# A change to a kernel

A Trainium2 kernel in raw Bass for eight cores. Each change is traced through the code before it is run; then its result is given, and at the end why.

## The inputs

From the reference program:

~~~python
kernel_name = 'mk_vit_tower_d4_tok_img256_r4_0267ca'
~~~

The reference program's inputs, by name, type and shape, before any split over the cores:

~~~text
x: float32 [2, 64, 128, 64]
L0_tok_W: float32 [64, 1152]
L0_attn_W: float32 [64, 64]
L0_ffn_gate_w: float32 [64, 16]
L0_ffn_gate_b: float32 [16]
L0_ffn_w1: float32 [16, 64, 128]
L0_ffn_w2: float32 [16, 64, 128]
L0_ffn_w3: float32 [16, 128, 64]
L1_attn_ln1_g: float32 [64]
L1_attn_ln1_b: float32 [64]
L1_attn_qkv_w: float32 [64, 192]
L1_attn_qkv_b: float32 [192]
L1_attn_bias_table: float32 [1023]
L1_attn_scale: float32 []
L1_attn_proj_w: float32 [64, 64]
L1_attn_proj_b: float32 [64]
L1_attn_ln2_g: float32 [64]
L1_attn_ln2_b: float32 [64]
L1_ffn_router_w: float32 [8, 64]
L1_ffn_w1: float32 [8, 64, 64]
L1_ffn_b1: float32 [8, 64]
L1_ffn_w2: float32 [8, 64, 64]
L1_ffn_b2: float32 [8, 64]
L2_attn_Wq: float32 [4, 64, 64]
L2_attn_Wk: float32 [4, 64, 64]
L2_attn_Wv: float32 [4, 64, 64]
L2_attn_Wo: float32 [4, 64, 64]
L2_attn_bo: float32 [4, 64]
L2_attn_ln1_g: float32 [4, 64]
L2_attn_ln1_b: float32 [4, 64]
L2_attn_W1: float32 [4, 64, 256]
L2_attn_b1: float32 [4, 256]
L2_attn_W2: float32 [4, 256, 64]
L2_attn_b2: float32 [4, 64]
L2_attn_ln2_g: float32 [4, 64]
L2_attn_ln2_b: float32 [4, 64]
L2_ffn_router_w1: float32 [64, 32]
L2_ffn_router_b1: float32 [32]
L2_ffn_router_w2: float32 [32, 6]
L2_ffn_router_b2: float32 [6]
L2_ffn_expert_w1: float32 [6, 64, 64]
L2_ffn_expert_b1: float32 [6, 64]
L2_ffn_expert_w2: float32 [6, 64, 64]
L2_ffn_expert_b2: float32 [6, 64]
L2_ffn_expert_w3: float32 [6, 64, 64]
L2_ffn_expert_b3: float32 [6, 64]
L3_attn_WQ: float32 [64, 512]
L3_attn_WK: float32 [64, 512]
L3_attn_WV: float32 [64, 512]
L3_attn_Wout: float32 [512, 64]
L3_attn_bout: float32 [64]
L3_ffn_sW1: float32 [64, 64]
L3_ffn_sb1: float32 [64]
L3_ffn_sW2: float32 [64, 128]
L3_ffn_sb2: float32 [128]
L3_ffn_sW3: float32 [128, 64]
L3_ffn_sb3: float32 [64]
L3_ffn_eW1: float32 [4, 64, 128]
L3_ffn_eb1: float32 [4, 128]
L3_ffn_eW2: float32 [4, 128, 64]
L3_ffn_eb2: float32 [4, 64]
L3_ffn_eW3: float32 [4, 64, 64]
L3_ffn_eb3: float32 [4, 64]
L3_ffn_gW: float32 [64, 4]
L3_ffn_gb: float32 [4]
~~~

## The kernel

This version passes the check below. Parts that the changes do not touch are left out, as marked.

~~~python
from contextlib import ExitStack
import numpy as np
import concourse.bass as bass
from concourse import mybir
F32 = mybir.dt.float32
F32R = mybir.dt.float32r
U32 = mybir.dt.uint32
ACT = mybir.ActivationFunctionType
ALU = mybir.AluOpType
AX = mybir.AxisListType
P = 128
CORES, BATCHES = 8, 2
SHARES = CORES // BATCHES
C, TIME, V = 64, 128, 64
D = 64
PATCH, STRIDE = 16, 8
NPATCH = TIME // STRIDE
N = V * NPATCH
NT = N // P
BANK = 512
# ... lines 21 to 37 left out
class Layout:
# ... lines 39 to 43 left out
    def __getitem__(self, name):
        return slice(*self.at[name])
# ... lines 46 to 130 left out
class Signal:
    def __init__(self, nc, name):
        self.sem, self.base = nc.alloc_semaphore(name), 0
# ... lines 134 to 137 left out
def wide(ap, n):
    return ap.unsqueeze(2).to_broadcast([ap.shape[0], ap.shape[1], n])
def rows_over(ap, n):
    return ap.unsqueeze(1).to_broadcast([ap.shape[0], n, ap.shape[1]])
class Tower:
# ... lines 143 to 149 left out
            name = f"{name}_{self.named[name]}"
        return (ctx or self.ctx).enter_context(self.nc.sbuf_tensor(name, shape, dt))
    def counter(self, name):
        if name not in self.counters:
            self.counters[name] = Signal(self.nc, name)
        return self.counters[name]
    def w(self, name):
        return self.w_full[:, self.full[name]]
    def r(self, name):
        return self.w_row[:, self.row[name]]
    def wait_turned(self, pe):
        first, last = self.counter("ln_xt_copied"), self.counter("ln_xt_last")
        pe.wait_ge(first.sem, first(0))
        pe.wait_ge(last.sem, last(0))
    def wait_weights(self, engine):
        first, second = self.counter("rt_first_kept"), self.counter("rt_second_kept")
        engine.wait_ge(first.sem, first(0))
        engine.wait_ge(second.sem, second(0))
    def keep_warm(self, bank, products):
        for _ in range(products):
            self.nc.tensor.matmul(self.ps[:, bank, :], self.idle[:, 0:P], self.idle[:, :], start=True, stop=True)
# ... lines 171 to 182 stand in the diff
        xs = tw.sb("series", [P, NB, 4, V], ctx=ctx)
        wks = tw.sb("wk_rows", [TAP_ROWS, TAP_SETS * C + PATCH * TAP_FEATURES], ctx=ctx)
        taps = tw.sb("taps", [P, 2, 4, D], ctx=ctx)
        ht = tw.sb("embed_t", [P, V, NPATCH // 2], ctx=ctx)
        attn = tw.early_lay["l0_attn"]
        rest = slice(attn.stop, tw.early_lay.n)
        ident = tw.full["ident"]
        block = tw.block
# ... lines 191 to 210 stand in the diff
            sp.dma_start(tw.w_row[:, :], row.partition_broadcast(P)).then_inc(tw.row_landed, 16)
        @block.scalar
# ... lines 213 to 220 stand in the diff
        @block.tensor
        def _(pe):
            pe.wait_ge(wk_landed, 16)
            width = TAP_FEATURES * PATCH // 2
            for n in range(TAP_SETS):
                for u in range(2):
                    dft = wks[:, TAP_SETS * C + u * width:TAP_SETS * C + (u + 1) * width]
                    bank, c = TAPS + n // 5, n % 5 * width
                    mm = nc.tensor.matmul(ps[64 * u:64 * u + 64, bank, c:c + width],
                                          wks[:, n * C:(n + 1) * C], dft, start=True, stop=True)
# ... lines 231 to 240 stand in the diff
                        first = 2 * NI * b + hh + par
                        mm = nc.tensor.matmul(ps[64 * par:64 * par + 64, b, 0:NI * V], taps[:, hh, s, :],
                                              xs[:, first:first + 2 * NI - 1:2, s, :], start=(k == 0), stop=(k == 7))
# ... lines 244 to 249 stand in the diff
                if vhi % 2:
                    mm.then_inc(turned, 1)
        @block.vector
        def _(dve):
            nc.vector.memset(tw.minus_half[:, :], -0.5)
            nc.vector.memset(h[:, :, :], 0.0).then_inc(idle_made, 1)
            dve.wait_ge(idle_made, 1)
            nc.vector.tensor_copy(tw.idle[:, :], h[:, :, :].rearrange("p t d -> p (t d)")).then_inc(idle_made, 1)
            for n in range(2):
                dve.wait_ge(taps_ready, n + 1)
                j0, nj = 5 * TAP_FEATURES * n, min(5 * TAP_FEATURES, D - 5 * TAP_FEATURES * n)
# ... lines 261 to 266 stand in the diff
        @block.gpsimd
        def _(pool):
            pool.wait_ge(attn_landed, 32)
def await_weights(tw, pool):
    pool.wait_ge(tw.early_landed, 32)
    pool.wait_ge(tw.full_landed, 16)
    pool.wait_ge(tw.row_landed, 16)
class Norm:
    def __init__(self, tw, ctx, tpg=TPG, halves=G, twice=False, kind="ln_"):
        self.tw, self.tpg, self.halves, self.twice, self.begun = tw, tpg, halves, twice, 0
        nt = halves * tpg
        self.moments, self.xc = tw.sb("ln_moments", [P, nt, 3], ctx=ctx), tw.sb("ln_xc", [P, nt, D], ctx=ctx)
        self.rstd = tw.sb("ln_rstd", [P, nt], ctx=ctx)
        self.widened = tw.sb("ln_widened", [P, nt], ctx=ctx)
        self.taken, self.eps_added, self.rooted, self.centred, self.gained, self.normed = (
            tw.counter(kind + n) for n in ("taken", "eps_added", "rooted", "centred", "gained", "normed"))
    def half(self, b):
        return slice(self.tpg * b, self.tpg * (b + 1))
    def begin(self, dve, x):
        self.tile_moments(dve, x, 0, 0)
        self.centre(dve, x, 0, 0)
# ... lines 288 to 300 left out
    def take_rows(self, rows, b):
        nc, first = self.tw.nc, self.tpg * b
        for k in range(self.tpg // 2):
            t = first + 2 * k
            ins = nc.vector.bn_stats(self.moments[:, t:t + 2, :].rearrange("p t s -> p (t s)"),
                                     rows[:, k].rearrange("p r d -> p d r"))
# ... lines 307 to 323 left out
    def centre_rows(self, dve, rows, b, n):
# ... lines 325 to 327 left out
        nc.vector.tensor_tensor(self.by_pair(self.xc[:, t, :]), rows,
                                mean.unsqueeze(3).to_broadcast([P, self.tpg // 2, 2, D]), ALU.subtract)\
# ... lines 330 to 335 left out
    def scale(self, dve, y, b, n, gained=False, copies=None):
# ... lines 337 to 340 left out
        if copies:
            shape = [P, self.tpg, copies, D]
            ins = nc.vector.tensor_tensor(y[:, t], self.xc[:, t, :].unsqueeze(2).to_broadcast(shape),
                                          self.rstd[:, t].unsqueeze(2).unsqueeze(3).to_broadcast(shape), ALU.mult)
# ... lines 345 to 347 left out
    def keep_warm(self, pe, bank, first, products, early=False):
        self.tw.keep_warm(bank, products)
        for s, n in ((self.taken, 1), (self.taken, self.halves), (self.normed, 1))[:2 if early else 3]:
            pe.wait_ge(s.sem, s(first + n))
            self.tw.keep_warm(bank, products)
    def rows(self, dve, x, b_first, wait_rows):
# ... lines 354 to 361 left out
def norm_stage(tw, src, wait_rows, affine=None, keep=None, router=None, load=None, norm=None, warm=3, own=False, idle=1, left=None):
    nc = tw.nc
    turned, xt_copied, xt_last = tw.counter("ln_turned"), tw.counter("ln_xt_copied"), tw.counter("ln_xt_last")
    with ExitStack() as ctx:
        norm = norm or (Norm(tw, ctx, NTO, 1) if own else Norm(tw, ctx))
        H = norm.halves
        COLS = NTO * P if own else TPG // 2 * P
        x = tw.sb("ln_twofold", [P, NTO, 2, D], ctx=ctx) if own else keep if keep is not None else tw.xn
# ... lines 370 to 372 left out
        def pair_of(k):
            if own:
                return x[:, k].rearrange("p a d -> p (a d)")
            return x[:, 2 * k:2 * k + 2, :].rearrange("p t d -> p (t d)")
        if load:
            @block.sync
            def _(sp):
                tile, source, landed = load
                sp.dma_start(tile, source).then_inc(landed, 16)
        @block.vector
        def _(dve):
            norm.rows(dve, src, 0, wait_rows)
            for g in range(H):
                norm.scale(dve, x, g, g, copies=2 if own else None)
            dve.wait_ge(turned.sem, turned(H))
            last, source = tw.xt[:, COLS * (H - 1):COLS * H], tw.ps[:, H - 1, 0:COLS]
            if affine:
                ins = nc.vector.tensor_scalar(last, source, affine[0], affine[1], ALU.mult, ALU.add)
            else:
                ins = nc.vector.tensor_copy(last, source)
# ... lines 393 to 396 left out
        def _(act):
            if router:
                router.load_table(act)
            for g in range(H - 1):
                act.wait_ge(turned.sem, turned(g + 1))
# ... lines 402 to 404 left out
                else:
                    ins = nc.scalar.copy(dst, source)
# ... lines 407 to 415 left out
        def _(pe):
            norm.keep_warm(pe, idle, 0, warm, True)
            for i in range(H):
# ... lines 419 to 423 left out
                mm.then_inc(turned.sem, 1)
            if router is None:
                tw.keep_warm(3, 2)
            if router:
# ... lines 428 to 434 left out
                router.keep_warm(pe, router.warm)
                router.turn(pe)
    norm.passed(H)
    turned.passed(H)
# ... lines 439 to 442 left out
def attention_stage(tw, name, groups, QT, scale, query, keys, value, post, bias_strips, finish, out, beside=None,
                    behind=None, following=None, warm=0, opening=None, filling=5):
    nc, ps = tw.nc, tw.ps
    UG = 2 * QT
# ... lines 447 to 449 left out
    Q = QT * P
# ... lines 451 to 453 left out
        tw.counter(x) for x in ("o_ready", "o_copied", "y_ready", "y_scaled", "inv_ready", "y_added"))
    unscaled = tw.counter("s_unscaled")
    S_BANK, T_BANK, O_BANK = 0, 4, 6
    n_add = 2 if finish != "store" else 0
    with ExitStack() as ctx:
# ... lines 459 to 471 left out
        def rows_of(half):
            return slice(D * half, D * half + D)
        @block.tensor
        def _(pe):
            tw.wait_turned(pe)
            opening.products(pe)
            for i in range(U + 2 * UG + 5):
                if i < U:
                    g, j, nt = parts(i)
                    if i == 2:
                        opening.wait_second(pe)
                        tw.keep_warm(T_BANK, filling)
# ... lines 484 to 490 left out
                    for r in range(2):
                        row = slice(D * r, D * r + D)
# ... lines 493 to 531 left out
            tw.keep_warm(S_BANK, warm)
            if behind:
                behind.keep_warm(pe, S_BANK)
        @block.scalar
        def _(act):
            opening.copies_even(act)
            for i in range(U + 2 * UG + 5):
                opening.keep_even(act, i)
                if 2 <= i < U + 2:
# ... lines 541 to 545 left out
                    nc.scalar.copy(prob_t[:, g % 2, j, :, nt * P + D:(nt + 1) * P],
# ... lines 547 to 558 left out
                if s == 0 and 0 <= g < NG:
# ... lines 560 to 562 left out
                    nc.scalar.copy(o_sb[:, g % 2, :], ps[:, O_BANK + g % 2, 0:Q]).then_inc(o_copied.sem, 1)
        @block.vector
        def _(dve):
            opening.copies_odd(dve)
            for i in range(U + 2 * UG + 5):
# ... lines 568 to 614 left out
                if s == 0 and 0 <= g < NG:
# ... lines 616 to 619 left out
                    rows = ps[:, O_BANK + g % 2, 0:Q].rearrange("p (n e) -> p n e", n=UG)
                    if finish == "store":
                        dve.wait_ge(behind.inverted.sem, behind.inverted(g + 1))
                        for k in range(UG):
                            n, j = divmod(k, 2)
                            ins = nc.vector.scalar_tensor_tensor(
                                out=out(g, j)[:, n, :], in0=rows[:, k], scalar=behind.inverse[:, g, n, j:j + 1],
# ... lines 627 to 635 left out
                    else:
                        nc.vector.tensor_tensor(y_sb[:, g % 2].rearrange("p n j e -> p (n j) e"), rows,
# ... lines 638 to 667 left out
class QueryOpening:
    FIRST, SECOND = 6, 4
    def __init__(self, tw, qt, weights, bias=None):
        self.tw, self.qt, self.weights, self.bias = tw, qt, weights, bias
# ... lines 672 to 674 left out
    def make_queries(self, pe, b):
        tw, cols = self.tw, slice(HALF * b, HALF * (b + 1))
        for r in range(2):
            row = slice(D * r, D * r + D)
# ... lines 679 to 681 left out
    def even_queries(self, act, b):
        cols = slice(HALF * b, HALF * (b + 1))
# ... lines 684 to 722 left out
class KeyOpening(QueryOpening):
# ... lines 724 to 736 left out
    def make_keys(self, pe, b):
        tw, cols = self.tw, slice(HALF * b, HALF * (b + 1))
        for r in range(2):
            row = slice(D * r, D * r + D)
# ... lines 741 to 748 left out
    def copies_even(self, act):
        self.even_queries(act, 0)
        for b in range(G):
            cols = slice(HALF * b, HALF * (b + 1))
# ... lines 753 to 756 left out
    def copies_odd(self, dve):
        self.odd_queries(dve, 0)
        for b in range(G):
            cols = slice(HALF * b, HALF * (b + 1))
# ... lines 761 to 768 left out
    def behind_scores(self, pe, i):
        nc, ps = self.tw.nc, self.tw.ps
        if i == 0:
            for r in range(2):
                row = slice(D * r, D * r + D)
# ... lines 774 to 792 left out
    def keep_odd(self, dve, i):
        nc, ps = self.tw.nc, self.tw.ps
        if i == 1:
            dve.wait_ge(self.folded.sem, self.folded(1))
            nc.vector.tensor_scalar(self.columns[:, :], ps[0:D, self.SHIFT, 0:1].to_broadcast([D, P]), self.value_bias[0:D],
# ... lines 798 to 814 left out
class HeadOpening(QueryOpening):
# ... lines 816 to 823 left out
    def make_queries(self, pe, b):
        tw = self.tw
        for m in range(self.PER):
            for r in range(2):
                row = slice(D * r, D * r + D)
# ... lines 829 to 834 left out
    def even_queries(self, act, b):
        act.wait_ge(self.q_made.sem, self.q_made(b + 1))
        self.tw.nc.scalar.copy(*self.heads(b, 0)).then_inc(self.q_even.sem, 1)
# ... lines 838 to 840 left out
    def behind_scores(self, pe, i):
        if i == 0:
            for k in range(HEADS // 2):
                for r in range(2):
                    row = slice(D * r, D * r + D)
# ... lines 846 to 853 left out
    def block(self, r):
        row = slice(D * r, D * r + D)
        return self.post[row, :, row], self.tw.ps[row, self.POST, 0:HEADS // 2 * D].rearrange("p (k d) -> p k d", d=D)
    def keep_even(self, act, i):
        if i == 1:
            act.wait_ge(self.cleared.sem, self.cleared(1))
            act.wait_ge(self.folded.sem, self.folded(1))
            self.tw.nc.scalar.copy(*self.block(0)).then_inc(self.post_even.sem, 1)
# ... lines 862 to 872 left out
class Router:
    def __init__(self, tw, experts, gate, bias, second_softmax, selectors, ups, next_func, hidden=None, own=False,
                 paired=False, warm=()):
        self.paired, self.warm = paired, warm
        self.tw, self.E, self.gate, self.bias, self.second = tw, experts, gate, bias, second_softmax
        self.selectors, self.ups, self.next_func, self.hidden = selectors, ups, next_func, hidden
        self.own, self.halves, self.tpg = own, 1 if own else G, NTO if own else TPG
        self.nt, self.w = self.halves * self.tpg, self.tpg * P // (2 if paired else 1)
        self.made, self.step, self.ex, self.turned, self.cleared = (
# ... lines 882 to 890 left out
    def place(self, ctx):
        tw, E, nt = self.tw, self.E, self.nt
# ... lines 893 to 902 left out
        self.share = tw.sb("rt_share", [P, nt], ctx=ctx)
# ... lines 904 to 906 left out
        self.both = tw.sb("rt_both", [P, nt, E], ctx=ctx)
# ... lines 908 to 912 left out
    def parts(self, b, k):
        t = slice(self.tpg * b, self.tpg * (b + 1))
# ... lines 915 to 918 left out
        tw, E = self.tw, self.E
# ... lines 920 to 924 left out
    def score(self, pe, g):
        nc, tw, E = self.tw.nc, self.tw, self.E
        if self.hidden:
            cols = slice(g * HALF, (g + 1) * HALF)
            for r in range(2):
                row = slice(D * r, D * r + D)
# ... lines 931 to 942 left out
        else:
            for t in range(self.tpg):
                r, row = t % 2, slice(D * (t % 2), D * (t % 2) + D)
                c = t * P if self.own else g * HALF + t // 2 * P
# ... lines 947 to 951 left out
    def keep_warm(self, pe, steps):
        for step in steps:
            pe.wait_ge(self.step.sem, self.after(step, self.halves - 1))
            self.tw.keep_warm(4, 1)
    def turn(self, pe):
        nc, tw = self.tw.nc, self.tw
        pe.wait_ge(self.cleared.sem, self.cleared(3))
        for g in range(self.halves):
            pe.wait_ge(self.step.sem, self.after(self.LAST, g))
            n = self.tpg // 2 if self.paired else self.tpg
            for k in range(n):
                both = self.cp[:, n * g + k]
                rows = both.rearrange("p r a e -> p (r a e)") if self.paired else both.rearrange("p a e -> p (a e)")
                mm = nc.tensor.transpose(tw.ps[:, self.TURN + g, k * P:(k + 1) * P], rows, tw.w("ident"))
            mm.then_inc(self.turned.sem, 1)
    def exponentials(self, act):
        nc, tw = self.tw.nc, self.tw
        def half(b):
            return slice(self.tpg * b, self.tpg * (b + 1))
# ... lines 971 to 982 left out
        at, source = (self.SHARE, self.share) if self.second else (self.GAP, self.gap)
# ... lines 984 to 987 left out
        for g in range(1, self.halves, 2):
            act.wait_ge(self.turned.sem, self.turned(g + 1))
            nc.scalar.copy(tw.ct[:, self.w * g:self.w * g + self.w], tw.ps[:, self.TURN + g, 0:self.w])\
# ... lines 991 to 1001 left out
    def choose(self, dve):
        nc, tw, E = self.tw.nc, self.tw, self.E
        def half(b):
            return slice(self.tpg * b, self.tpg * (b + 1))
        def tiles(b):
            return range(self.tpg * b, self.tpg * (b + 1))
        lg, top, idx, idf, wt, hit, c2, both = (self.lg, self.top, self.idx, self.idf, self.wt, self.hit, self.c2,
                                                self.both)
# ... lines 1010 to 1017 left out
        for b in range(self.halves):
# ... lines 1019 to 1021 left out
            else:
                bias = self.bias.unsqueeze(1).unsqueeze(1).to_broadcast([P, self.tpg // 2, 2, E])
# ... lines 1024 to 1046 left out
        if self.second:
# ... lines 1048 to 1053 left out
            for b in range(self.halves):
                wait_step(b, 7)
                done(b, nc.vector.scalar_tensor_tensor(out=self.share[:, half(b)], in0=self.ebelow[:, half(b), E],
# ... lines 1057 to 1090 left out
        for g in range(0, self.halves, 2):
            dve.wait_ge(self.turned.sem, self.turned(g + 1))
            nc.vector.tensor_copy(tw.ct[:, self.w * g:self.w * g + self.w], tw.ps[:, self.TURN + g, 0:self.w])\
                .then_inc(self.first_kept.sem, 1)
    def passed(self):
# ... lines 1096 to 1099 left out
        self.turned.passed(self.halves)
# ... lines 1101 to 1105 left out
BY_PRODUCT = 3
class SwigluUps:
    def __init__(self, tw, ctx):
        self.tw, self.ahead, self.buffers = tw, 4, 6
# ... lines 1110 to 1112 left out
        self.xs = tw.sb("x0_xs", [P, 2, BANK], ctx=ctx)
# ... lines 1114 to 1123 left out
    def product_pair(self, name, e, bank, tokens, made):
        nc, tw = self.tw.nc, self.tw
        first = tw.early_lay[name].start + e * H0
        for r in range(2):
            row = slice(D * r, D * r + D)
# ... lines 1129 to 1132 left out
        earlier = e - 1 if e < self.ahead else e
# ... lines 1134 to 1136 left out
    def weighted_products(self, pe, e):
# ... lines 1138 to 1140 left out
        self.product_pair("l0_w2", e, self.second_bank(e), self.xs[:, e % 2, :], self.up2)
# ... lines 1142 to 1154 left out
class PairUps:
    def __init__(self, tw, ctx, pairs, w1, b1, func, second=None):
        self.tw, self.pairs, self.w1, self.b1, self.func, self.second = tw, pairs, w1, b1, func, second
# ... lines 1158 to 1177 left out
    def products(self, pe, u):
        nc, tw, apart = self.tw.nc, self.tw, 1 if self.second else 2
        if u >= apart:
            pe.wait_ge(self.act1.sem, self.act1(u - apart + 1))
        for r in range(2):
            row = slice(D * r, D * r + D)
# ... lines 1184 to 1190 left out
        nc, tw = self.tw.nc, self.tw
# ... lines 1192 to 1204 left out
        self.tw, self.pairs, self.w1, self.b1, self.func, self.shared = tw, pairs, w1, b1, func, shared
# ... lines 1206 to 1222 left out
        nc, tw = self.tw.nc, self.tw
# ... lines 1224 to 1239 left out
def sums_out(tw, act, yt, down, downs, y_copied):
    act.wait_ge(down.sem, down(downs))
    for b in range(G):
        cols = slice(TPG // 2 * P * b, TPG // 2 * P * (b + 1))
        tw.nc.scalar.copy(yt[:, cols], tw.ps[:, 6, cols]).then_inc(y_copied.sem, 1)
def swiglu_experts_stage(tw, h, ups, later, strips, following):
    nc, ps = tw.nc, tw.ps
    up, up2, silu, scaled, hid_ready, silus, xs = ups.up, ups.up2, ups.silu, ups.scaled, ups.hid_ready, ups.silus, ups.xs
# ... lines 1248 to 1251 left out
    IDLE = 2
    weights_out = nc.alloc_semaphore("x0_weights_out")
    pairs_landed = {k: nc.alloc_semaphore(f"x0_landed{k}") for k in range(BY_PRODUCT // 2, E0 // 2)}
    with ExitStack() as ctx:
        rows = tw.sb("x0_rows", [P, E0 - BY_PRODUCT, BANK], ctx=ctx)
# ... lines 1257 to 1260 left out
        def _(sp):
            tw.wait_weights(sp)
            sp.dma_start(tw.spread_rows, tw.ct[:, :]).then_inc(weights_out, 16)
            sp.wait_ge(weights_out, 16)
# ... lines 1265 to 1269 left out
            for raw, src in later:
                for half in range(2):
                    sp.dma_start(raw[64 * half:64 * half + 64, :], src).then_inc(tw.later_landed, 16)
            sp.dma_start(strips[0][:, :, :], strips[1]).then_inc(tw.strips_landed, 16)
# ... lines 1274 to 1314 left out
        def _(dve):
            def weight_tokens(e):
# ... lines 1317 to 1324 left out
                nc.vector.tensor_tensor(xs[:, e % 2, :], tw.xt[:, :], weights, ALU.mult).then_inc(scaled.sem, 1)
# ... lines 1326 to 1350 left out
def pair_experts_stage(tw, h, ups, w3, b3, extra, following):
    nc, ps = tw.nc, tw.ps
# ... lines 1353 to 1358 left out
    IDLE = 1
    with ExitStack() as ctx:
# ... lines 1361 to 1364 left out
        def _(pe):
# ... lines 1366 to 1426 left out
            tw.keep_warm(IDLE, 6)
# ... lines 1428 to 1465 left out
def own_experts_stage(tw, h, ups, mid, w3, b3, extra):
    nc, ps = tw.nc, tw.ps
# ... lines 1468 to 1473 left out
    with ExitStack() as ctx:
# ... lines 1475 to 1481 left out
        def _(pe):
            tw.wait_weights(pe)
            for i in range(U + 4):
# ... lines 1485 to 1501 left out
                last = i - 2
                if 0 <= last < U and (last % 2 == 1 or last == U - 1):
                    pe.wait_ge(hid_ready.sem, hid_ready(last + 1))
                    for u in range(last - last % 2, last + 1):
# ... lines 1506 to 1511 left out
                if 0 <= u < U and not is_shared(u):
                    t, q = u // NS, u % NS
                    cols = slice(t * W, (t + 1) * W)
# ... lines 1515 to 1529 left out
        def _(act):
            for i in range(U + 4):
# ... lines 1532 to 1541 left out
                if (i - 2) % NS == 0 and 0 <= t < groups:
                    act.wait_ge(down.sem, down(NS * (t + 1)))
                    nc.scalar.copy(yt[:, t % 2, :], ps[:, Y + t % 2, 0:W]).then_inc(y_copied.sem, 1)
        @block.vector
        def _(dve):
            for i in range(U + 5):
# ... lines 1548 to 1561 left out
                if (i - 4) % NS == 0 and 0 <= t < groups:
                    rows = h[:, tpg * t:tpg * t + tpg, :]
                    nc.vector.tensor_tensor(rows, rows, extra, ALU.add).then_inc(y_kept.sem, 1)
                    dve.wait_ge(y_kept.sem, y_kept(t + 1))
                    dve.wait_ge(y_ready.sem, y_ready(t + 1))
                    nc.vector.tensor_tensor(rows, rows, ps[:, Y + t % 2, 0:tpg * D].rearrange("p (k d) -> p k d", d=D),
# ... lines 1568 to 1576 left out
def encoder_layers_stage(tw, x, h, wait_added, matrices, norm, following):
    nc, ps = tw.nc, tw.ps
    DH = D // HEADS2
    scale = float(DH) ** -0.25
    HD = TPG * HEADS2
    KP = TPG // 2
    turned, xt_copied, xt_second, x_kept = (tw.counter("en_" + s) for s in ("turned", "xt_copied", "xt_second", "x_kept"))
# ... lines 1584 to 1599 left out
    LOW = slice(0, HALF)
    QUERIES_FIRST = (1, 0)
    def tiles(b):
        return slice(TPG * b, TPG * (b + 1))
    def cols(b):
        return slice(HALF * b, HALF * (b + 1))
    def row(r):
        return slice(D * r, D * r + D)
# ... lines 1608 to 1624 left out
    def over_head(ap):
        return ap.unsqueeze(2).to_broadcast([P, HD, DH])
    with ExitStack() as ctx:
# ... lines 1628 to 1642 left out
        def normed_queries(engine, b):
            for par in range(2):
                part = slice(par * HD // 2, (par + 1) * HD // 2)
                ins = engine.tensor_tensor(
                    qn[:, TPG * b + par:TPG * (b + 1):2, :].rearrange("p k (h d) -> p k h d", d=DH),
                    qe[:, b, part, :].rearrange("p (k h) d -> p k h d", k=KP),
                    over_head(qiv[:, b, :])[:, part, :].rearrange("p (k h) d -> p k h d", k=KP), ALU.mult)
            return ins
        @block.vector
        def _(dve):
# ... lines 1653 to 1664 left out
            for m in range(2 * LAYERS):
# ... lines 1666 to 1669 left out
                else:
                    norm.rows(dve, h, 0, wait_added)
                    for b in range(G):
                        norm.scale(dve, normed, b, b)
                if which:
                    dve.wait_ge(turned.sem, turned(G * m + 2))
# ... lines 1676 to 1693 left out
                def query_less(i):
                    b = QUERIES_FIRST[i]
                    dve.wait_ge(q_max.sem, q_max(r + i + 1))
                    for par in range(2):
                        part = slice(par * HD // 2, (par + 1) * HD // 2)
                        ins = nc.vector.tensor_tensor(
                            qc[:, b, part, :].rearrange("p (k h) d -> p k h d", k=KP),
                            queries_values(b, 0)[:, par].rearrange("p k (h d) -> p k h d", d=DH),
                            over_head(qmx[:, b, :])[:, part, :].rearrange("p (k h) d -> p k h d", k=KP), ALU.subtract)
# ... lines 1703 to 1734 left out
            last = 2 * LAYERS - 1
            for b in range(G):
                wait_sums(dve, last, b)
                following.take_rows(sums(last, b), b)
                following.join(dve, b, b)
                following.centre_rows(dve, sums(last, b), b, b)
        @block.scalar
        def _(act):
            def keep_x(m, b):
                act.wait_ge(norm.centred.sem, norm.centred(G * m + b + 1))
                nc.scalar.copy(by_pair(x[:, tiles(b), :]), sums(m - 1, b)).then_inc(x_kept.sem, 1)
            def copy_xt(m, b):
                act.wait_ge(turned.sem, turned(G * m + b + 1))
                nc.scalar.activation(tw.xt[:, cols(b)], turn_place(m, b), ACT.Identity, bias=tw.w("l2_ln_b")[:, m:m + 1],
                                     scale=tw.w("l2_ln_g")[:, m:m + 1]).then_inc(xt_copied.sem, 1)
            for m in range(2 * LAYERS):
# ... lines 1751 to 1780 left out
                for b in range(G):
                    act.wait_ge(qv_made.sem, qv_made(r + b + 1))
                    nc.scalar.copy(values[:, b], queries_values(b, 1)).then_inc(values_copied.sem, 1)
# ... lines 1784 to 1787 left out
                nc.scalar.copy(ekt[:, 1].rearrange("p k d -> p (k d)"), ps[:, TURN + 1, LOW]).then_inc(k_second.sem, 1)
                for i, b in enumerate(QUERIES_FIRST):
                    act.wait_ge(q_turned.sem, q_turned(r + i + 1))
                    nc.scalar.copy(qt[:, b].rearrange("p k c -> p (k c)"), ps[:, TURN + b, LOW]).then_inc(q_copied.sem, 1)
            for b in range(G):
                act.wait_ge(following.centred.sem, following.centred(b + 1))
                nc.scalar.copy(by_pair(h[:, tiles(b), :]), sums(2 * LAYERS - 1, b)).then_inc(h_kept.sem, 1)
# ... lines 1795 to 1816 left out
        def _(pe):
            def wait_taken(m, b):
                pe.wait_ge(norm.taken.sem, norm.taken(G * m + b + 1))
            def turn(m, b):
# ... lines 1821 to 1825 left out
                mm.then_inc(turned.sem, 1)
            def carry(m, b):
# ... lines 1828 to 1832 left out
                for n, rows in enumerate(kept):
                    if m % 2:
                        nc.tensor.matmul(ps[:, OUT + b, LOW], tw.w("ident"), rows[:, tiles(b), :].rearrange("p t d -> p (t d)"),
                                         start=(n == 0), stop=False)
                        continue
                    for par in range(2):
                        nc.tensor.matmul(ps[:, QV + 2 * b + par, 0:KP * D], tw.w("ident"),
                                         by_pair(rows[:, tiles(b), :])[:, :, par], start=True, stop=False)
            for layer in range(LAYERS):
# ... lines 1842 to 1868 left out
                tw.keep_warm(WARM[0], 1)
                wait_taken(m, 0)
                tw.keep_warm(WARM[0], 2)
                wait_taken(m, 1)
                tw.keep_warm(WARM[0], 1)
                turn(m, 0)
                tw.keep_warm(WARM[0], 2)
# ... lines 1876 to 1908 left out
                tw.keep_warm(CTX, 2)
# ... lines 1910 to 1922 left out
                tw.keep_warm(WARM[1], 3)
                carry(m, 0)
                wait_taken(m, 1)
                tw.keep_warm(WARM[1], 2)
# ... lines 1927 to 1946 left out
                tw.keep_warm(WARM[1], 1)
# ... lines 1948 to 1967 left out
def scale_encoder_weights(tw, pool):
    keys = tw.mid[:, tw.mid_lay["l2_k0"].start:tw.mid_lay[f"l2_k{LAYERS - 1}"].stop]
    pool.tensor_scalar(keys, keys, float(D // HEADS2) ** -0.25, 1.0, ALU.mult, ALU.mult)
    rows = tw.w_row[:, tw.row["l2_bo0"].start:tw.row[f"l2_bo{LAYERS - 1}"].stop]
    pool.tensor_scalar(rows, rows, 1.0 / HEADS2, 1.0, ALU.mult, ALU.mult)
class NormedBranch:
    def __init__(self, tw, ctx, x, scale, shift, gamma, beta, h):
        self.tw, self.x, self.scale, self.shift, self.gamma, self.beta, self.h = tw, x, scale, shift, gamma, beta, h
# ... lines 1976 to 1978 left out
    def half(self, g):
        return slice(TPG * g, TPG * (g + 1))
# ... lines 1981 to 1994 left out
    def keep_warm(self, pe, bank):
        for s in (self.norm.taken, self.norm.rooted):
            pe.wait_ge(s.sem, s(G))
            self.tw.keep_warm(bank, 4)
# ... lines 1999 to 2008 left out
class ScoreMatrices:
    def __init__(self, tw, qk, a):
        self.tw, self.qk, self.a = tw, qk, a
        self.made, self.kept = (tw.counter(x) for x in ("sm_made", "sm_kept"))
        self.BANKS = 2
    def products(self, pe):
        nc, qk = self.tw.nc, self.qk
        pe.wait_ge(self.tw.qk_landed, 16)
        for hd in range(HEADS):
            r = slice(64 * (hd % 2), 64 * (hd % 2) + 64)
# ... lines 2019 to 2023 left out
    def keep(self, act):
        act.wait_ge(self.made.sem, self.made(1))
        for k in range(self.BANKS):
            self.tw.nc.scalar.copy(self.a[:, k::2, :], self.tw.ps[:, 2 + k, :].rearrange("p (m c) -> p m c", c=P))\
                .then_inc(self.kept.sem, 1)
def vit_tower_kernel(nc, x, wk, early, mid, late, full, row, toeplitz, qk, out):
    with ExitStack() as ctx:
        tw = Tower(nc, ctx)
        tw.ps = ctx.enter_context(nc.psum_tensor("ps", [P, 8, BANK], F32))
        tw.block = ctx.enter_context(nc.Block())
        h = tw.h = tw.sb("h", [P, NT, D])
        tw.xt = tw.sb("xt", [P, BANK])
        tw.w_full = tw.sb("w_full", [P, tw.full.n])
        tw.w_row = tw.sb("w_row", [P, tw.row.n])
        tw.idle = tw.sb("idle", [P, BANK], F32R)
        tw.minus_half = tw.sb("minus_half", [P, NT])
        tw.mid = tw.sb("mid", [P, tw.mid_lay.n])
        tw.late = tw.sb("late", [P, tw.late_lay.n])
        tw.spread_rows = nc.dram_tensor("spread_rows", (P, BANK), F32).ap()
        tw.early_landed, tw.full_landed, tw.row_landed, tw.later_landed, tw.strips_landed, tw.out_landed = (
            nc.alloc_semaphore(name) for name in ("early_landed", "full_landed", "row_landed", "later_landed",
                                                  "strips_landed", "out_landed"))
        tw.spread_ready = tw.counter("xp_spread")
        tw.bias_added = nc.alloc_semaphore("bias_added")
        tw.tokens_made = [nc.alloc_semaphore(f"tokens_made{b}") for b in range(G)]
        tw.qk_landed = nc.alloc_semaphore("qk_landed")
        a3 = tw.sb("a3", [P, HEADS, P])
        qk_rows = tw.sb("qk_rows", [P, 2, HEADS // 2, P])
        tw.table = tw.sb("table", [P, 1])
        tw.xn = tw.sb("xn", [P, NT, D])
# ... lines 2054 to 2075 left out
        with ExitStack() as l0:
# ... lines 2077 to 2092 left out
            swiglu_experts_stage(tw, h, ups, [(tw.mid, mid), (tw.late, late)], (strips, toeplitz), norm_l1)
# ... lines 2094 to 2134 left out
        with ExitStack() as l3:
# ... lines 2136 to 2144 left out
            attention_stage(tw, "a3", groups, NTO, float(1.0 / np.sqrt(D / HEADS).astype(np.float32)),
# ... lines 2146 to 2148 left out
        with ExitStack() as f3:
# ... lines 2150 to 2156 left out
            norm_stage(tw, h, wait_attended, router=Router(tw, E3, late_part("l3_gate"), tw.r("l3_gate_b"), True, tw.sel64, ups, ACT.Exp, own=True,
                                            warm=(3, 4, 5, 6, 8, 10, 11, 12)),
                       own=True)
# ... lines 2160 to 2164 left out
def store_stage(tw, h, out):
    block = tw.block
    @block.sync
    def _(sp):
        added = tw.counter("x_yadded")
        sp.wait_ge(added.sem, added(0))
        sp.dma_start(out.rearrange("(p k) j -> p (k j)", k=NTO), h[:, 0:NTO, :].rearrange("p k j -> p (k j)"))\
            .then_inc(tw.out_landed, 16)
        sp.wait_ge(tw.out_landed, 16)
def twice(a):
    return np.concatenate([a, a], axis=-1)
def pad_to(a, rows, cols):
    out = np.zeros((rows, cols), a.dtype)
    out[:a.shape[0], :a.shape[1]] = a
    return out
def blocks_of(a, b):
    out = np.zeros((a.shape[0] + b.shape[0], a.shape[1] + b.shape[1]), a.dtype)
# ... lines 2182 to 2184 left out
def side_by_side(a):
    return np.concatenate(list(a), axis=1)
def stacked_pairs(a):
    return np.concatenate([np.concatenate([a[i], a[i + 1]], 0) for i in range(0, len(a), 2)], 1)
def pair_columns(a):
    return np.ascontiguousarray(a.reshape(len(a) // 2, 2 * D).T)
def by_expert(a):
    out = np.zeros((P, a.shape[1]), a.dtype)
# ... lines 2193 to 2195 left out
def pack(layout, parts, rows):
    f = np.zeros((rows, layout.n), np.float32)
    for name, a in parts.items():
        c = layout[name]
        assert a.shape == (rows, c.stop - c.start), (name, a.shape)
# ... lines 2201 to 2203 left out
def lay_out(i):
    k, t = np.arange(FREQ)[:, None], np.arange(PATCH)[None, :]
    nf = FREQ // 2
    dft = np.where(k < nf, np.cos(2 * np.pi * k * t / PATCH), -np.sin(2 * np.pi * (k - nf) * t / PATCH))
    dft = (dft / np.sqrt(PATCH)).astype(np.float32)
    w = pad_to(i["L0_tok_W"], TAP_SETS * TAP_FEATURES, FREQ * C).reshape(TAP_SETS, TAP_ROWS, C)
    spread = np.zeros((TAP_FEATURES, FREQ, 2, TAP_FEATURES, 2, 4), np.float32)
    for j in range(TAP_FEATURES):
        spread[j, :, :, j] = dft.reshape(FREQ, 2, 2, 4).transpose(0, 2, 1, 3)
    arrays = {"wk": np.concatenate([w.transpose(1, 0, 2).reshape(TAP_ROWS, TAP_SETS * C),
                                                 spread.reshape(TAP_ROWS, -1)], 1)}
# ... lines 2215 to 2222 left out
    for n in range(LAYERS):
        mid[f"l2_k{n}"] = twice(i["L2_attn_Wk"][n])
        mid[f"l2_qv{n}"] = np.concatenate([i["L2_attn_Wq"][n], i["L2_attn_Wv"][n]], 1)
# ... lines 2226 to 2230 left out
    eye = np.eye(P, dtype=np.float32)
    row, col = np.arange(P)[:, None], np.arange(P)[None, :]
    full = {"ident": eye, "fold": eye[:, :D] + eye[:, D:],
            "expert_rows": (row % D == np.arange(E0)[None, :]).astype(np.float32),
            "pair_rows": ((row % 32 == np.arange(2 * E0)[None, :] // 2) & (row // D == np.arange(2 * E0)[None, :] % 2))
            .astype(np.float32),
            "iota": np.broadcast_to(np.arange(16, dtype=np.float32), (P, 16)),
            "head_mask": (row % D // HEADS2 == col % D // HEADS2).astype(np.float32),
            "l0_w3": side_by_side(i["L0_ffn_w3"]),
            "l1_ln": np.concatenate([np.stack([i["L1_attn_ln1_g"], i["L1_attn_ln1_b"]], 1)] * 2, 0),
# ... lines 2241 to 2249 left out
            "l3_vt": stacked_pairs(i["L3_attn_WV"].T.reshape(HEADS, D, D)),
            "l3_out": stacked_pairs(i["L3_attn_Wout"].reshape(HEADS, D, D)),
# ... lines 2252 to 2255 left out
    for n in range(LAYERS):
        full[f"l2_wo{n}"] = np.concatenate([i["L2_attn_Wo"][n]] * 2, 0)
        full[f"l2_w2{n}"] = np.concatenate([i["L2_attn_W2"][n][0:P], i["L2_attn_W2"][n][P:FF]], 1)
    full["l2_b2"] = np.concatenate([i["L2_attn_b2"].T] * 2, 0)
    full["l2_b1"] = np.concatenate([i["L2_attn_b1"][n].reshape(2, P).T for n in range(LAYERS)], 1)
    for s in "gb":
        norms = [i[f"L2_attn_ln{k}_{s}"][n] for n in range(LAYERS) for k in (1, 2)]
        full["l2_ln_" + s] = np.concatenate([np.stack(norms, 1)] * 2, 0)
    arrays["full"] = pack(full_layout(), full, P)
    rows = {"l0_gate_b": i["L0_ffn_gate_b"], "l1_scale": i["L1_attn_scale"].reshape(1),
            "l1_proj_b": i["L1_attn_proj_b"], "l2_rb2": i["L2_ffn_router_b2"], "l3_bout": i["L3_attn_bout"],
            "l3_sb3": i["L3_ffn_sb3"], "l3_gate_b": i["L3_ffn_gb"]}
    for n in ("ln2_g", "ln2_b"):
        rows["l1_" + n] = i["L1_attn_" + n]
    for k in range(LAYERS):
        rows[f"l2_bo{k}"] = i["L2_attn_bo"][k]
    arrays["row"] = pack(row_layout(), {k: v[None, :] for k, v in rows.items()}, 1)[0]
    def head_rows(w):
        t = w.T.reshape(HEADS // 2, P, D).transpose(1, 0, 2)
        return twice(t).reshape(P, HEADS // 2 * P)
    arrays["qk"] = np.concatenate([head_rows(i["L3_attn_WQ"]), head_rows(i["L3_attn_WK"])], 1)
    return {k: np.ascontiguousarray(v) for k, v in arrays.items()}
def strips_of_share(table, share):
    p, qs, qu, ks, ku, c = np.ix_(*(np.arange(n) for n in (P, SHARES, 2, SHARES, 2, P)))
# ... lines 2280 to 2285 stand in the diff
    given = {k: np.asarray(v) for k, v in inputs.items()}
    shared = lay_out(given)
    own = []
# ... lines 2289 to 2295 stand in the diff
    out = nc.dram_tensor("out_h", (OWN, D), F32, kind="ExternalOutput").ap()
    vit_tower_kernel(nc, out=out, **args)
    r = _run(nc, [{"in_" + k: a for k, a in (shared | mine).items()} for mine in own], core_ids=list(range(CORES)))
    shares = [r.results[core]["out_h"] for core in range(CORES)]
    return np.stack([np.concatenate(shares[SHARES * b:SHARES * (b + 1)]) for b in range(BATCHES)])
~~~

## The check

Each version is built for the chip and then run in the instruction-level simulator with its race detector on. The run must end, and the outputs must be finite and agree with the reference within bounds. A version can fail by a data race, a semaphore race, a deadlock, NaN or inf, wrong values, a read of memory that it has not written, or a refusal by the build. The simulator fills memory that was never written with NaN and refuses most reads of bytes that still belong to an earlier tile.

## Change 1, to the kernel above

~~~diff
--- before.py
+++ after.py
@@ -171,12 +171,12 @@
 def embed_stage(tw, x, wk, early, full, row):
     nc, h, ps = tw.nc, tw.h, tw.ps
     NB = NPATCH + 1
-    PARTS = 4
+    PARTS = 2
     NI = NPATCH // 2 // PARTS
     wk_landed, ident_landed, attn_landed = (nc.alloc_semaphore(n) for n in ("wk_landed", "ident_landed", "attn_landed"))
     x_landed = [nc.alloc_semaphore(f"x_landed{b}") for b in range(PARTS)]
-    taps_ready, taps_copied, conv_ready, conv_copied, turned = (
-        nc.alloc_semaphore("embed_" + n) for n in ("taps_ready", "taps_copied", "conv_ready", "conv_copied", "turned"))
+    taps_ready, taps_copied, conv_ready, conv_copied, rest_copied, turned = (
+        nc.alloc_semaphore("embed_" + n) for n in ("taps_ready", "taps_copied", "conv_ready", "conv_copied", "rest_copied", "turned"))
     idle_made = nc.alloc_semaphore("idle_made")
     TAPS, TURN, IDLE = 4, 2, 6
     with ExitStack() as ctx:
@@ -191,20 +191,15 @@
         @block.sync
         def _(sp):
             sp.dma_start(wks[:, :], wk).then_inc(wk_landed, 16)
-            blocks = x[0].rearrange("c (m u s) v -> u c m (s v)", u=2, s=4)
-            starts = [0] + [2 * NI * part + 1 for part in range(1, PARTS)] + [NPATCH]
+            starts = [0] + [2 * NI * part + 1 for part in range(1, PARTS)] + [NB]
             for part in range(PARTS):
                 m = slice(starts[part], starts[part + 1])
-                for u in range(2):
-                    rows = xs[64 * u:64 * u + 64]
-                    sp.dma_start(rows[:, m].rearrange("c m s v -> c m (s v)"), blocks[u][:, m])\
-                        .then_inc(x_landed[part], 16)
-                    if part == PARTS - 2:
-                        sp.dma_start(rows[:, NPATCH], x[0, :, TIME - 1:TIME, :].to_broadcast([C, 4, V]))\
-                            .then_inc(x_landed[PARTS - 1], 16)
+                sp.dma_start(xs[:, m].rearrange("p m s v -> p (m s v)"), x[:, m].rearrange("p m s v -> p (m s v)"))\
+                    .then_inc(x_landed[part], 16)
             sp.dma_start(tw.w_full[:, ident], full[:, ident]).then_inc(ident_landed, 16)
             for half in range(2):
                 sp.dma_start(tw.early[64 * half:64 * half + 64, attn], early[:, attn]).then_inc(attn_landed, 16)
+            sp.wait_ge(x_landed[PARTS - 1], 16)
             for half in range(2):
                 sp.dma_start(tw.early[64 * half:64 * half + 64, rest], early[:, rest]).then_inc(tw.early_landed, 16)
             sp.dma_start(tw.w_full[:, ident.stop:], full[:, ident.stop:]).then_inc(tw.full_landed, 16)
@@ -213,8 +208,9 @@
         def _(act):
             for b in range(PARTS):
                 act.wait_ge(conv_ready, b + 1)
-                nc.scalar.copy(ht[:, :, NI * b:NI * (b + 1)].rearrange("p v n -> p n v"),
-                               ps[:, b, 0:NI * V].rearrange("p (n v) -> p n v", v=V)).then_inc(conv_copied, 1)
+                v = slice(0, V if b < PARTS - 1 else V // 2)
+                nc.scalar.copy(ht[:, v, NI * b:NI * (b + 1)].rearrange("p v n -> p n v"),
+                               ps[:, b, 0:NI * V].rearrange("p (n v) -> p n v", v=V)[:, :, v]).then_inc(conv_copied, 1)
             act.wait_ge(turned, 2)
             nc.scalar.copy(h[:, TPG:NT, :].rearrange("p t j -> p (t j)"), ps[:, TURN + 1, 0:TPG * D])\
                 .then_inc(tw.tokens_made[1], 1)
@@ -231,10 +227,10 @@
                 if n % 5 == 4:
                     mm.then_inc(taps_ready, 1)
             pe.wait_ge(idle_made, 2)
-            tw.keep_warm(IDLE, 7)
+            tw.keep_warm(IDLE, 3)
             pe.wait_ge(taps_copied, 2)
             for b in range(PARTS):
-                pe.wait_ge(x_landed[b], 16 * 2 * (2 if b == PARTS - 1 else 1))
+                pe.wait_ge(x_landed[b], 16)
                 for k in range(8):
                     hh, s = k // 4, k % 4
                     for par in range(2):
@@ -244,6 +240,7 @@
                 mm.then_inc(conv_ready, 1)
             pe.wait_ge(ident_landed, 16)
             pe.wait_ge(conv_copied, PARTS)
+            pe.wait_ge(rest_copied, 1)
             for vhi in range(4):
                 mm = nc.tensor.transpose(ps[:, TURN + vhi // 2, vhi % 2 * P:(vhi % 2 + 1) * P],
                                          ht[:, 16 * vhi:16 * vhi + 16, :].rearrange("p v n -> p (v n)"), tw.w("ident"))
@@ -261,6 +258,10 @@
                 nc.vector.tensor_copy(taps[:, :, :, j0:j0 + nj],
                                       ps[:, TAPS + n, 0:8 * nj].rearrange("p (j h s) -> p h s j", h=2, s=4))\
                     .then_inc(taps_copied, 1)
+            dve.wait_ge(conv_ready, PARTS)
+            nc.vector.tensor_copy(ht[:, V // 2:, NI * (PARTS - 1):].rearrange("p v n -> p n v"),
+                                  ps[:, PARTS - 1, 0:NI * V].rearrange("p (n v) -> p n v", v=V)[:, :, V // 2:])\
+                .then_inc(rest_copied, 1)
             dve.wait_ge(turned, 1)
             nc.vector.tensor_copy(h[:, 0:TPG, :].rearrange("p t j -> p (t j)"), ps[:, TURN, 0:TPG * D])\
                 .then_inc(tw.tokens_made[0], 1)
@@ -2280,6 +2281,10 @@
     distance = OWN * ((ks + share) % SHARES - (qs + share) % SHARES) + 2 * (c - p) + ku - qu
     strips = table[np.minimum(distance + N - 1, len(table) - 1)].reshape(P, NT, NT // 2, 2, P)
     return np.ascontiguousarray(strips.transpose(0, 1, 3, 2, 4).reshape(P, NT, N))
+def series_of_blocks(x):
+    blocks = x.reshape(C, NPATCH, 2, 4, V).transpose(2, 0, 1, 3, 4)
+    last = np.broadcast_to(x[None, :, None, TIME - 1:TIME, :], (2, C, 1, 4, V))
+    return np.ascontiguousarray(np.concatenate([blocks, last], axis=2).reshape(P, NPATCH + 1, 4, V))
 def kernel(**inputs):
     import concourse.bacc as _bacc
     from concourse.bass_utils import run_bass_kernel_spmd as _run
@@ -2289,7 +2294,7 @@
     for core in range(CORES):
         which, share = divmod(core, SHARES)
         x = np.roll(given["x"][which:which + 1], -share * V // SHARES, axis=3)
-        own.append({"x": np.ascontiguousarray(x), "toeplitz": strips_of_share(given["L1_attn_bias_table"], share)})
+        own.append({"x": series_of_blocks(x[0]), "toeplitz": strips_of_share(given["L1_attn_bias_table"], share)})
     nc = _bacc.Bacc("TRN2", target_bir_lowering=False, num_devices=1)
     args = {k: nc.dram_tensor("in_" + k, a.shape, mybir.dt.from_np(a.dtype), kind="ExternalInput").ap()
             for k, a in (shared | own[0]).items()}
~~~

### Trace

1. Hunks in order.
 - `PARTS` 4→2, so `NI` = 16//2//2 = 4. New semaphore `rest_copied`; `x_landed` has two entries.
 - Sync: one DMA of 128 partitions per part into `xs`, source `x[:, m]`, `starts` ending in `NB`. New `sp.wait_ge(x_landed[PARTS - 1], 16)` before the `rest` loads.
 - Scalar: the last part's copy from `ps[:, b]` to `ht` takes only v 0:32.
 - Tensor: `keep_warm(IDLE, 3)`, wait of 16 per `x_landed`, new wait `rest_copied` ≥ 1.
 - Vector: new copy of v 32:64 of the last part, from PSUM bank `PARTS - 1`, incrementing `rest_copied`.
 - Host: `series_of_blocks`, used for input `x`.

2. Host layout. `x[0]` is (64, 128, 64). The reshape to (C, 16, 2, 4, V) reads time as 8m + 4u + s, and the transpose (2,0,1,3,4) gives (u, c, m, s, v). The removed loads used `"c (m u s) v -> u c m (s v)"` into rows 64u + c, which is the same placement. `last` is (2, 64, 1, 4, 64), filled from TIME − 1, and becomes m = 16, as the removed broadcast did for both u. The concatenation reshapes to (128, 17, 4, 64). `NB` is 17, so shapes and values agree. The lines by which `vit_tower_kernel` hands `x` on are left out; the printed uses are those of the embed stage.

3. DMA slices. `starts` = [0, 9, 17]. Part 0 writes m 0..8 and part 1 writes m 9..16, so all of `xs` is written once. Each (m s v) run is contiguous on both sides. The partition comes from dim 0, so the SBUF access pattern is legal.

4. Does the convolution read ahead of a load? `first = 2 * NI * b + hh + par`, sliced `first:first + 7:2`. For b = 0, first is 0..2 and the highest m is 8, in part 0. For b = 1, first is 8..10 and the highest m is 16, in part 1, with part 0 already waited for. Each `x_landed[b]` gets one DMA of 16, and 16 is that DMA's full count. The removed wait totals (32 and 64) matched two and four DMAs; the new ones match one. Nothing is read early.

5. Sync queue. The new wait comes after both series DMAs, the ident DMA and the attn DMAs have been issued. Nothing that this wait depends on stands behind it, since a DMA that was issued needs no later sync instruction. The `rest` loads only start later, and `await_weights` still waits for 32, 16 and 16. No cycle arises here.

6. PSUM banks of the convolution. `ps[64 * par:64 * par + 64, b, 0:NI * V]` is 256 fp32 columns, or 1,024 bytes in a 2 KiB bank. b takes banks 0 and 1. The taps hold banks 4 and 5, warming holds bank 6 and the transposes banks 2 and 3. While ACT reads bank 0, PE writes bank 1: different banks. The `par` groups lie in partitions 0:64 and 64:128, different quadrants, so one group's `start` leaves the other's written-bits alone. The 16 products run k = 0..7 with start on k = 0 for each `par`.

7. Do the copies fill `ht`? `ht` is [128, 64, 8]. b = 0 on ACT writes v 0:64, n 0:4. b = 1 on ACT writes v 0:32, n 4:8, and DVE writes v 32:64, n 4:8. These are disjoint and complete. The transposes wait for `conv_copied` ≥ 2, which ACT gives twice, and for `rest_copied` ≥ 1, which DVE gives once. All of `ht` is visible before PE reads it. Operands are fp32, PSUM to SBUF, legal on both engines.

8. Can the DVE queue stall? Ahead of the new copy, DVE needs `taps_ready` 1 and 2. PE gives those before it waits for `taps_copied` ≥ 2. DVE then waits for `conv_ready` ≥ 2, which needs the loads, the taps and `idle_made` ≥ 2, which DVE gives before its taps copies. `turned` follows on PE after `rest_copied`, and DVE waits for `turned` only after issuing the copy. The chain is acyclic.

9. Neighbours of the new DVE copy across engines. ACT at b = 1 has `act.wait_ge(conv_ready, b + 1)`, that is 2, then reads `ps[:, 1, 0:256]` restricted to v 0:32. DVE has `dve.wait_ge(conv_ready, PARTS)`, also 2, then reads `ps[:, PARTS - 1, 0:NI * V]`, bank 1, restricted to v 32:64. Both cover partitions 0:128, so all four quadrants. Does anything order them? ACT signals `conv_copied`, which DVE does not wait for; DVE signals `rest_copied`, which ACT does not wait for. Only PE joins the two, afterwards. The same increment releases both.

10. Could ACT be far enough behind to separate them? ACT's earlier work is one bank 0 copy, released a full part of 16 products earlier, so ACT is normally idle at the release. DVE has likewise finished the taps. Even an unlucky delay would give no guaranteed order. Columns v 0:32 and v 32:64 of each n differ, but both are inside bank 1.

11. Do two reads matter? The Trainium skill's PSUM page states that ScalarE and VectorE accesses to one bank and quadrant collide, reads against reads included, even at disjoint columns; the hardware does not arbitrate, it raises `PSUM_COLLISION`, and the readers get wrong data. The kernel's own lines keep such reads apart: `act.wait_ge(following.centred.sem, following.centred(b + 1))` holds ACT's copy of `sums` until DVE has finished `centre_rows` on the same PSUM rows. The embed stage has no such wait. This is an unordered bank conflict.

12. Remaining places. Four fewer warming products change no data, since bank 6 is only overwritten. After the transposes, ACT reads bank 3 once `turned` is 2, and DVE reads bank 2 once `turned` is 1, while PE writes bank 3. These are different banks.

13. Weighing. Layout, loads, counts and waits all close. The one fault is the simultaneous read of PSUM bank 1 by ACT and DVE, both released by `conv_ready` = 2 with nothing between them. It lies early in the kernel and is expected on ordinary schedules. The forecast is a failure by a PSUM bank conflict. What remains uncertain is whether the detector counts two reads of disjoint columns.

Verdict before the run: it fails with a data race (chance of passing: 27 in 100).

### Result

The version failed with a data race.

~~~text
PsumBankConflict: PSUM bank conflict (core 0): Activation READ(ps) and the earlier DVE READ(ps) both use PSUM bank 1, partitions 0-31, and nothing orders them: the earlier instruction is DVE instruction #6 and engine Activation is only synchronized with DVE instructions through #5.
Prior Instruction I-151 : DVE TensorCopy wait:S[embed_conv_ready]>=2 out=[dt.float32@embed_t_set+260:[[512, 128], [1, 4], [8, 32]]] in=[dt.float32@ps_set+544:[[4096, 128], [64, 4], [1, 32]]]  update:S[embed_rest_copied]++1
Current Instruction I-68 : ACT TensorCopy wait:S[embed_conv_ready]>=2 out=[dt.float32@embed_t_set+4:[[512, 128], [1, 4], [8, 32]]] in=[dt.float32@ps_set+512:[[4096, 128], [64, 4], [1, 32]]]  update:S[embed_conv_copied]++1
~~~

## Trying a fix

Steps 9 to 11 found it: I-151 is DVE's `rest_copied` copy at `ps` offset 544, I-68 ACT's at 512, both in bank 1 and released by `embed_conv_ready` ≥ 2. Separate banks for the two halves cure it and keep both copies free to overlap.

~~~diff
--- before.py
+++ after.py
@@ -211,5 +211,5 @@
                 v = slice(0, V if b < PARTS - 1 else V // 2)
                 nc.scalar.copy(ht[:, v, NI * b:NI * (b + 1)].rearrange("p v n -> p n v"),
-                               ps[:, b, 0:NI * V].rearrange("p (n v) -> p n v", v=V)[:, :, v]).then_inc(conv_copied, 1)
+                               ps[:, b, 0:NI * v.stop].rearrange("p (n v) -> p n v", v=v.stop)).then_inc(conv_copied, 1)
             act.wait_ge(turned, 2)
             nc.scalar.copy(h[:, TPG:NT, :].rearrange("p t j -> p (t j)"), ps[:, TURN + 1, 0:TPG * D])\
@@ -232,10 +232,12 @@
             for b in range(PARTS):
                 pe.wait_ge(x_landed[b], 16)
+                places = [(b, slice(0, V))] if b < PARTS - 1 else [(b, slice(0, V // 2)), (PARTS, slice(V // 2, V))]
                 for k in range(8):
                     hh, s = k // 4, k % 4
                     for par in range(2):
                         first = 2 * NI * b + hh + par
-                        mm = nc.tensor.matmul(ps[64 * par:64 * par + 64, b, 0:NI * V], taps[:, hh, s, :],
-                                              xs[:, first:first + 2 * NI - 1:2, s, :], start=(k == 0), stop=(k == 7))
+                        for bank, v in places:
+                            mm = nc.tensor.matmul(ps[64 * par:64 * par + 64, bank, 0:NI * (v.stop - v.start)], taps[:, hh, s, :],
+                                                  xs[:, first:first + 2 * NI - 1:2, s, v], start=(k == 0), stop=(k == 7))
                 mm.then_inc(conv_ready, 1)
             pe.wait_ge(ident_landed, 16)
@@ -261,5 +263,5 @@
             dve.wait_ge(conv_ready, PARTS)
             nc.vector.tensor_copy(ht[:, V // 2:, NI * (PARTS - 1):].rearrange("p v n -> p n v"),
-                                  ps[:, PARTS - 1, 0:NI * V].rearrange("p (n v) -> p n v", v=V)[:, :, V // 2:])\
+                                  ps[:, PARTS, 0:NI * V // 2].rearrange("p (n v) -> p n v", v=V // 2))\
                 .then_inc(rest_copied, 1)
             dve.wait_ge(turned, 1)
~~~

ACT now reads bank 1 and DVE bank 2. Each half fills 4 × 32 = 128 columns, and `conv_ready` still rises once, on the last product of both. Bank 2 is also `TURN`, but the transposes wait for `rest_copied`, so DVE has read it first. The new risk is the last part's 32 narrower products, with a sliced moving operand, or a fault further on that this one hid. Counts and layouts close, so passing is likely. Chance of passing: 88 in 100.

The patched version passed the check.

The pass confirms that, with the halves in banks 1 and 2, the check finds no conflict and the values agree; it was not run on a chip. The patch cures the fault and adds no wait: the ACT and DVE copies may still overlap. It gives up the single set of 16 products for the last part, which becomes 32 products of 128 columns, and it puts bank 2 to use before the transposes.

## Why change 1 failed

The rule that decides the case is on the Trainium skill's PSUM page: two engines may not use one bank and quadrant at the same time, and two reads of disjoint columns count. Before the change ACT was the only reader of the convolution's results, so no second engine's read could meet its own.

A chip would be harmed when the reads overlap: the page measured ScalarE reads with VectorE reads among the colliding pairs.

The trace in hindsight. The verdict before the run was right, and steps 9 to 11 decided it.

Step 2 left open how `x` reaches the stage, on omitted lines; the patched version keeps the same load lines and host layout and passes, which settles that for the simulator. Step 13's doubt, whether two reads of disjoint columns count, is settled by the message: they do. Step 10's view that ACT is normally idle at the release is an estimate that no run tested.

To carry over. When a PSUM evacuation is split between ScalarE and VectorE, check whether both halves lie in the same bank and quadrant and, if they do, whether a wait orders one engine's access after the other's has completed; disjoint columns and two reads do not make unordered accesses safe.
